# A change to a kernel

A Trainium2 kernel in Tile for eight cores. Each change is traced through the code before it is run; then its result is given, and at the end why.

## The reference

~~~python
import numpy as np
import jax
import jax.numpy as jnp
def _softmax(x, axis=-1):
    return jax.nn.softmax(x, axis=axis)
def _gelu(x):
    return jax.nn.gelu(x, approximate=True)
def _silu(x):
    return jax.nn.silu(x)
def _sigmoid(x):
    return jax.nn.sigmoid(x)
def _layernorm(x, axis=-1, eps=1e-05):
    m = jnp.mean(x, axis=axis, keepdims=True)
    v = jnp.var(x, axis=axis, keepdims=True)
    return (x - m) / jnp.sqrt(v + eps)
def _scatter_add(tgt, idx, src, axis=0):
    return tgt.at[idx].add(src)
def _segment_sum(src, seg, n):
    return jax.ops.segment_sum(src, seg, n)
kernel_name = 'mk_prb_d1_jaxref_r4_da2450'
def setup_float32(seed: int=0):
    np.random.seed(seed)
    _w = jnp.asarray
    def _L0_attn_setup():
        import jax, jax.numpy as jnp
        import numpy as np
        EMBED_DIM = 256
        NUM_HEADS = 16
        HEAD_DIM = EMBED_DIM // NUM_HEADS
        def _sinusoid_pos_emb(seq_len, dim):
            pos = jnp.arange(seq_len, dtype=jnp.float32)
            idx = jnp.arange(dim // 2, dtype=jnp.float32)
            inv_freq = 1.0 / 10000.0 ** (2.0 * idx / dim)
            ang = pos[:, None] * inv_freq[None, :]
            return jnp.concatenate([jnp.sin(ang), jnp.cos(ang)], axis=-1)
        def _relative_shift(x):
            b, h, s, _ = x.shape
            x = jnp.pad(x, ((0, 0), (0, 0), (0, 0), (1, 0)))
            x = x.reshape(b, h, s + 1, s)
            return x[:, :, 1:, :].reshape(b, h, s, s)
        key = jax.random.key(0)
        ks = jax.random.split(key, 12)
        D = EMBED_DIM
        sc = 1.0 / np.sqrt(D)
        inp = {'x': jax.random.normal(ks[0], (2, 512, D), dtype=jnp.float32)}
        for i, name in enumerate(['Wq', 'Wk', 'Wv', 'Wp', 'Wo']):
            inp[name] = jax.random.normal(ks[1 + i], (D, D), dtype=jnp.float32) * sc
            inp['b' + name[1].lower()] = jnp.zeros((D,), dtype=jnp.float32)
        inp['u'] = jax.random.normal(ks[6], (1, NUM_HEADS, 1, HEAD_DIM), dtype=jnp.float32) * 0.05
        inp['v'] = jax.random.normal(ks[7], (1, NUM_HEADS, 1, HEAD_DIM), dtype=jnp.float32) * 0.05
        return inp
    _L0_attn_in = _L0_attn_setup()
    def _L0_ffn_setup():
        import jax, jax.numpy as jnp
        import numpy as np
        N, T, D = (4, 1024, 256)
        NUM_EXPERTS = 8
        EXPERT_CAP = 2.0
        MLP_RATIO = 4
        HIDDEN = MLP_RATIO * D
        key = jax.random.key(0)
        k1, k2, k3, k4 = jax.random.split(key, 4)
        x = jax.random.normal(k1, (N, T, D), dtype=jnp.float32)
        gate_w = jax.random.truncated_normal(k2, -2.0, 2.0, (D, NUM_EXPERTS), dtype=jnp.float32) * 0.02
        w1 = jax.random.normal(k3, (NUM_EXPERTS, D, HIDDEN), dtype=jnp.float32) * 0.02
        w2 = jax.random.normal(k4, (NUM_EXPERTS, HIDDEN, D), dtype=jnp.float32) * 0.02
        return {'x': x, 'gate_w': gate_w, 'w1': w1, 'w2': w2}
    _L0_ffn_in = _L0_ffn_setup()
    _d = {'L0_attn_x': _L0_attn_in['x'], 'L0_attn_Wq': _L0_attn_in['Wq'], 'L0_attn_bq': _L0_attn_in['bq'], 'L0_attn_Wk': _L0_attn_in['Wk'], 'L0_attn_bk': _L0_attn_in['bk'], 'L0_attn_Wv': _L0_attn_in['Wv'], 'L0_attn_bv': _L0_attn_in['bv'], 'L0_attn_Wp': _L0_attn_in['Wp'], 'L0_attn_bp': _L0_attn_in['bp'], 'L0_attn_Wo': _L0_attn_in['Wo'], 'L0_attn_bo': _L0_attn_in['bo'], 'L0_attn_u': _L0_attn_in['u'], 'L0_attn_v': _L0_attn_in['v'], 'L0_ffn_gate_w': _L0_ffn_in['gate_w'], 'L0_ffn_w1': _L0_ffn_in['w1'], 'L0_ffn_w2': _L0_ffn_in['w2']}
    _x0 = _d['L0_attn_x']
    _d['L0_attn_x'] = jax.random.normal(jax.random.fold_in(jax.random.key(0), 1), (32, 512, 256), dtype=_x0.dtype)
    del _x0
    return _d
def reference_float32(L0_attn_x, L0_attn_Wq, L0_attn_bq, L0_attn_Wk, L0_attn_bk, L0_attn_Wv, L0_attn_bv, L0_attn_Wp, L0_attn_bp, L0_attn_Wo, L0_attn_bo, L0_attn_u, L0_attn_v, L0_ffn_gate_w, L0_ffn_w1, L0_ffn_w2):
    def _L0_attn_ref(x, Wq, bq, Wk, bk, Wv, bv, Wp, bp, Wo, bo, u, v):
        import jax, jax.numpy as jnp
        import numpy as np
        EMBED_DIM = 256
        NUM_HEADS = 16
        HEAD_DIM = EMBED_DIM // NUM_HEADS
        def _sinusoid_pos_emb(seq_len, dim):
            pos = jnp.arange(seq_len, dtype=jnp.float32)
            idx = jnp.arange(dim // 2, dtype=jnp.float32)
            inv_freq = 1.0 / 10000.0 ** (2.0 * idx / dim)
            ang = pos[:, None] * inv_freq[None, :]
            return jnp.concatenate([jnp.sin(ang), jnp.cos(ang)], axis=-1)
        def _relative_shift(x):
            b, h, s, _ = x.shape
            x = jnp.pad(x, ((0, 0), (0, 0), (0, 0), (1, 0)))
            x = x.reshape(b, h, s + 1, s)
            return x[:, :, 1:, :].reshape(b, h, s, s)
        B, S, D = x.shape
        H, P = (NUM_HEADS, HEAD_DIM)
        def heads(t):
            return t.reshape(B, S, H, P).transpose(0, 2, 1, 3)
        q = heads(x @ Wq + bq)
        k = heads(x @ Wk + bk)
        val = heads(x @ Wv + bv)
        pos = _sinusoid_pos_emb(S, D) @ Wp + bp
        pos = pos.reshape(S, H, P).transpose(1, 0, 2)
        content_score = jnp.einsum('bhsp,bhtp->bhst', q + u, k)
        pos_score = jnp.einsum('bhsp,htp->bhst', q + v, pos)
        pos_score = _relative_shift(pos_score)
        score = (content_score + pos_score) / jnp.sqrt(jnp.float32(P))
        weights = jax.nn.softmax(score, axis=-1)
        out = jnp.einsum('bhst,bhtp->bhsp', weights, val)
        out = out.transpose(0, 2, 1, 3).reshape(B, S, D)
        return out @ Wo + bo
    def _L0_ffn_ref(x, gate_w, w1, w2):
        import jax, jax.numpy as jnp
        import numpy as np
        N, T, D = (4, 1024, 256)
        NUM_EXPERTS = 8
        EXPERT_CAP = 2.0
        MLP_RATIO = 4
        HIDDEN = MLP_RATIO * D
        x = x.astype(jnp.float32)
        n, t, d = x.shape
        k = int(EXPERT_CAP * t / NUM_EXPERTS)
        scores = jnp.einsum('ntd,de->nte', x, gate_w)
        probs = jax.nn.softmax(scores, axis=-1)
        probs = jnp.transpose(probs, (0, 2, 1))
        g, m = jax.lax.top_k(probs, k)
        xin = jax.vmap(lambda xb, mb: xb[mb])(x, m)
        h = jax.nn.gelu(jnp.einsum('nekd,edf->nekf', xin, w1))
        h = jnp.einsum('nekf,efd->nekd', h, w2)
        weighted = g[..., None] * h
        flat_idx = (m + jnp.arange(n, dtype=m.dtype)[:, None, None] * t).reshape(-1)
        out = jnp.zeros((n * t, d), dtype=jnp.float32).at[flat_idx].add(weighted.reshape(-1, d))
        out = out.reshape(n, t, d)
        return out.astype(jnp.bfloat16)
    x = L0_attn_x
    xn = _layernorm(x, axis=-1)
    x = x + _L0_attn_ref(xn, L0_attn_Wq, L0_attn_bq, L0_attn_Wk, L0_attn_bk, L0_attn_Wv, L0_attn_bv, L0_attn_Wp, L0_attn_bp, L0_attn_Wo, L0_attn_bo, L0_attn_u, L0_attn_v) + _L0_ffn_ref(xn, L0_ffn_gate_w, L0_ffn_w1, L0_ffn_w2)
    return x
_drawn_inputs = setup_float32
def setup_float32(seed=0):
    import zlib
    import numpy as np
    out = dict(_drawn_inputs(seed))
    spreads = {'L0_attn_bq': (0.0, 0.747),
     'L0_attn_bk': (0.0, 0.8),
     'L0_attn_bv': (0.0, 0.1),
     'L0_attn_bp': (0.0, 0.8),
     'L0_attn_bo': (0.0, 0.1)}
    factors = {'L0_attn_u': 8.0, 'L0_attn_v': 8.0}
    for name, (base, spread) in spreads.items():
        noise = np.random.default_rng([zlib.crc32(name.encode()), seed]).standard_normal(out[name].shape)
        drawn = base * np.exp(spread * noise) if base else spread * noise
        out[name] = jnp.asarray(drawn.astype(out[name].dtype))
    for name, factor in factors.items():
        out[name] = (out[name] * factor).astype(out[name].dtype)
    return out
def setup_inputs():
    return {k: jnp.asarray(v).astype(jnp.bfloat16) for k, v in setup_float32(0).items()}
def reference(**inputs):
    out = reference_float32(**{k: v.astype(jnp.float32) for k, v in inputs.items()})
    return jax.tree.map(lambda v: v.astype(jnp.bfloat16), out)
~~~

## The kernel

This version passes the check below.

~~~python
import numpy as np
import ml_dtypes
import concourse.bass as bass
from concourse import mybir
BF = mybir.dt.bfloat16
F32 = mybir.dt.float32
U16 = mybir.dt.uint16
ACTF = mybir.ActivationFunctionType
ALU = mybir.AluOpType
AX = mybir.AxisListType
NF = 44
KHI = 33
NR = 2 * NF - 1
NP = 88
EPS = 1e-5
def input_shard_spec():
    return {"L0_attn_x": (("core_a", "core_b", "hbm"), None, None)}
def _tables():
    idx = np.arange(128.0)
    w = 10000.0 ** (-2 * idx / 256)
    fr = np.concatenate([np.linspace(0, w[KHI], NF - KHI), w[:KHI]])
    mm = np.arange(512.0)
    E = np.concatenate([np.sin(mm[:, None] * w), np.cos(mm[:, None] * w)], 1)
    m = mm - 255.5
    B = np.concatenate([np.cos(m[:, None] * fr), np.sin(m[:, None] * fr[1:])], 1)
    M = np.linalg.lstsq(B, E, rcond=1e-13)[0]
    def tab(a):
        a = a[:, None] * fr
        return np.concatenate([np.cos(a), np.sin(a[:, 1:])], 1).T
    j = np.arange(512.0)
    EL = np.zeros((96, 512))
    EU = np.zeros((96, 512))
    EL[:NR] = tab(j - 0.5)
    EU[:NR] = tab(j - 512.5)
    EL[NP] = 1.0
    EU[NP + 1] = 1.0
    b = (j[None, :] - 256.0) * fr[:, None]
    CS = np.zeros((96, 2, 512))
    CS[:NF, 0] = np.cos(b)
    CS[NF:NR, 0] = np.cos(b[1:])
    CS[:NF, 1] = -np.sin(b)
    CS[NF:NR, 1] = np.sin(b[1:])
    MX = np.zeros((256, 194))
    MX[:, :NR] = M.T
    MX[:, 96 + 1:96 + NF] = M[NF:].T
    MX[:, 96 + NF:96 + NR] = M[1:NF].T
    em1 = np.concatenate([np.cos(-256.5 * fr), np.sin(-256.5 * fr[1:])])
    MX[:, 192] = M.T @ em1
    BPI = np.zeros((1, 194))
    BPI[0, 0] = 1.0
    BPI[0, 192] = 1.0
    return EL, EU, CS, MX, BPI
def _bf(a):
    return np.ascontiguousarray(a).astype(ml_dtypes.bfloat16)
def kernel(tc, ins, outs):
    nc = tc.nc
    PS = bass.MemoryType.PSUM
    DR = bass.MemoryType.DRAM
    out = outs[0]
    xin_d = ins["L0_attn_x"]
    EL, EU, CS, MX, BPI = _tables()
    p = np.arange(128)
    ident = np.eye(128)
    iota = np.tile(np.arange(128.0)[None], (128, 1))
    mxh = _bf(MX).astype(np.float64)
    mxl = MX - mxh
    mxp = np.zeros((128, 2, 2, 194))
    for d in range(2):
        mxp[:, d, 0] = mxh[128 * d:128 * d + 128]
        mxp[:, d, 1] = mxl[128 * d:128 * d + 128]
    hm = np.zeros((128, 2, 16))
    for hf in range(2):
        for r in range(128):
            hm[r, hf, hf * 8 + r // 16] = 1.0
    bpi = np.zeros((128, 194))
    bpi[0] = BPI[0]
    c16_np = np.concatenate([ident, iota + 1.0, hm.reshape(128, -1)], 1)
    mxc_np = np.concatenate([mxp.reshape(128, -1), bpi], 1)
    O_ID, O_IO, O_HM = 0, 128, 256
    O_BP = 4 * 194
    c32_np = np.concatenate(
        [ident, ((p // 16) % 2 == 0)[:, None], ((p // 16) % 2 == 1)[:, None], p[:, None] + 1, (p != 127)[:, None]], 1
    ).astype(np.float32)
    etab_np = np.zeros((128, 4, 512))
    etab_np[0:96] = np.concatenate([EL[:, None], EU[:, None], CS], 1)
    mask_np = np.ascontiguousarray((p[:, None] > p[None, :126] + 1).astype(np.uint16))
    c16_d = nc.inline_tensor(_bf(c16_np), name="c16")
    mxc_d = nc.inline_tensor(_bf(mxc_np), name="mxc")
    c32_d = nc.inline_tensor(np.ascontiguousarray(c32_np), name="c32")
    zr_d = nc.inline_tensor(_bf(np.zeros((32, 4 * 514))), name="zrows")
    et_d = nc.inline_tensor(_bf(etab_np), name="etab")
    mk_d = nc.inline_tensor(mask_np, name="umask")
    vec, act, pool, pe, sp = nc.vector, nc.scalar, nc.gpsimd, nc.tensor, nc.sync
    with (
        tc.tile_pool(name="keep", bufs=1) as keep,
        tc.tile_pool(name="dram", bufs=1, space=DR) as dram,
    ):
        x_sb = keep.tile([128, 16, 256], BF, name="x_sb")
        for b in range(4):
            sp.dma_start(out=x_sb[:, 4 * b:4 * b + 4, :],
                         in_=xin_d[b].rearrange("(t p) d -> p t d", p=128))
        c32 = keep.tile([128, 132], F32, name="c32t")
        act.dma_start(out=c32[:], in_=c32_d[:])
        c16 = keep.tile([128, c16_np.shape[1]], BF, name="c16t")
        act.dma_start(out=c16[:], in_=c16_d[:])
        idb = c16[:, O_ID:O_ID + 128]
        iot = c16[:, O_IO:O_IO + 128]
        id32 = c32[:, 0:128]
        def wload(name, n, eng):
            t = keep.tile([128, 2, n], BF, name=name.lower() + "_w")
            eng.dma_start(out=t[:], in_=ins["L0_" + name].rearrange("(c p) n -> p c n", p=128))
            return t
        gw = wload("ffn_gate_w", 8, act)
        cols_b = keep.tile([128, 5, 2], BF, name="cols_b")
        for i, nm in enumerate(["attn_bq", "attn_bk", "attn_bv"]):
            pool.dma_start(out=cols_b[:, i, :], in_=ins["L0_" + nm].rearrange("(c p) -> p c", p=128))
        for i, nm in enumerate(["attn_u", "attn_v"]):
            pool.dma_start(out=cols_b[:, 3 + i, :],
                           in_=ins["L0_" + nm].rearrange("a h b q -> (a h b q)").rearrange("(c p) -> p c", p=128))
        wq = wload("attn_Wq", 256, sp)
        wk = wload("attn_Wk", 256, sp)
        wv = wload("attn_Wv", 256, sp)
        wp = wload("attn_Wp", 256, sp)
        wo = wload("attn_Wo", 256, sp)
        brow = keep.tile([1, 2, 256], BF, name="brow")
        sp.dma_start(out=brow[:, 0, :], in_=ins["L0_attn_bp"].rearrange("(a n) -> a n", a=1))
        sp.dma_start(out=brow[:, 1, :], in_=ins["L0_attn_bo"].rearrange("(a n) -> a n", a=1))
        umask = keep.tile([128, 126], U16, name="umask_t")
        sp.dma_start(out=umask[:], in_=mk_d[:])
        cst = keep.tile([96, 2, 512], BF, name="cst")
        sp.dma_start(out=cst[:], in_=et_d[0:96, 2:4, :])
        NG = 8
        KL = [keep.tile([128, 4, 512], BF, name=f"KL{i}") for i in range(2)]
        KU = [keep.tile([128, 4, 512], BF, name=f"KU{i}") for i in range(2)]
        GX = [keep.tile([128, 4, 514], BF, name=f"GX{i}") for i in range(NG)]
        PT = [keep.tile([128, 8 + 2048], BF, name=f"PT{i}") for i in range(3)]
        xn = keep.tile([128, 16, 256], BF, name="xn")
        qvT = keep.tile([128, 2, 2048], BF, name="qvT")
        V = keep.tile([128, 16, 16, 17], BF, name="V")
        EV = keep.tile([128, 16, 16, 17], BF, name="EV")
        E = keep.tile([128, 16, 16], BF, name="E")
        h2 = keep.tile([128, 4, 8, 256], BF, name="h2")
        pT = keep.tile([128, 4, 4, 8], F32, name="pT")
        pTb = keep.tile([128, 4, 4, 8], BF, name="pTb")
        posT = keep.tile([128, 4, 32], F32, name="posT")
        sdc = keep.tile([128, 16, 16], F32, name="sdc")
        ATz = keep.tile([128, 2, 2, 192], BF, name="ATz")
        bo_r = keep.tile([1, 256], BF, name="bo_r")
        ones = keep.tile([128, 128], BF, name="ones")
        vec.memset(ones[:], 1.0)
        qu_d = dram.tile([256, 2048], BF, name="qu_d")
        k_d = dram.tile([256, 2048], BF, name="k_d")
        pos_d = dram.tile([32, 512], BF, name="pos_d")
        y_d = [dram.tile([128, 1024], BF, name=f"y_d{b}") for b in range(3)]
        r_d = [dram.tile([8, 128 * 1024], BF, name=f"r_d{b}") for b in range(3)]
        with (
            tc.tile_pool(name="pro", bufs=1) as pro,
            tc.tile_pool(name="prt", bufs=3) as prt,
            tc.tile_pool(name="pps", bufs=3, space=PS) as pps,
            tc.tile_pool(name="pps1", bufs=1, space=PS) as pps1,
        ):
            warm = pro.tile([128, 1], F32, name="warm")
            act.activation(warm[:], ones[:, 0:1], ACTF.Exp)
            mxc = pro.tile([128, mxc_np.shape[1]], BF, name="mxc_t")
            sp.dma_start(out=mxc[:], in_=mxc_d[:])
            mhalf = pro.tile([128, 16], F32, name="mhalf")
            pool.memset(mhalf[:], -0.5)
            mv = pro.tile([128, 16, 2], F32, name="mv")
            rstd = pro.tile([128, 16], F32, name="rstd")
            xT = pro.tile([128, 2, 2048], BF, name="xT")
            xnT = pro.tile([128, 2, 2048], BF, name="xnT")
            man = tc.manual_schedule(engines={mybir.EngineType.DVE, mybir.EngineType.Pool})
            man.__enter__()
            cols = pro.tile([128, 5, 2], F32, name="cols")
            pool.tensor_copy(cols[:], cols_b[:])
            bqu = pro.tile([128, 2], F32, name="bqu")
            bqv = pro.tile([128, 2], F32, name="bqv")
            pool.tensor_tensor(bqu[:], cols[:, 0, :], cols[:, 3, :], op=ALU.add)
            pool.tensor_tensor(bqv[:], cols[:, 0, :], cols[:, 4, :], op=ALU.add)
            def flip(src, dst, b):
                for d in range(2):
                    tp = pps.tile([128, 512], BF, name="tp", tag="tp", bufs=2)
                    for t in range(4):
                        pe.transpose(tp[:, t * 128:(t + 1) * 128],
                                     src[:, 4 * b + t, d * 128:(d + 1) * 128], idb)
                    act.copy(dst[:, d, b * 512:(b + 1) * 512], tp[:])
            gs = pps1.tile([128, 8], F32, name="gs", tag="m2")
            for d in range(2):
                pe.matmul(gs[:], ones[:], gw[:, d, :], start=(d == 0), stop=(d == 1))
            gss = pro.tile([128, 8], F32, name="gss")
            act.copy(gss[:], gs[:])
            zp = pps1.tile([128, 16, 8], F32, name="zp", tag="m1")
            for b in range(4):
                for t in range(4 * b, 4 * b + 4):
                    st = prt.tile([128, 6], F32, name="st")
                    vec.bn_stats(st[:], x_sb[:, t, :])
                    vec.bn_aggr(mv[:, t, :], st[:])
                bs = slice(4 * b, 4 * b + 4)
                vec.tensor_scalar(rstd[:, bs], mv[:, bs, 1], EPS, None, op0=ALU.add)
                pool.tensor_tensor(rstd[:, bs], rstd[:, bs], mhalf[:, bs], op=ALU.pow)
                flip(x_sb, xT, b)
                for t in range(4 * b, 4 * b + 4):
                    for d in range(2):
                        pe.matmul(zp[:, t, :], xT[:, d, t * 128:(t + 1) * 128], gw[:, d, :],
                                  start=(d == 0), stop=(d == 1))
            mean = mv[:, :, 0]
            z = pro.tile([128, 16, 8], F32, name="z")
            B168 = [128, 16, 8]
            vec.tensor_tensor(z[:], mean.unsqueeze(2).broadcast_to(B168),
                              gss[:].unsqueeze(1).broadcast_to(B168), op=ALU.mult)
            vec.tensor_tensor(z[:], zp[:], z[:], op=ALU.subtract)
            vec.tensor_tensor(z[:], z[:], rstd[:].unsqueeze(2).broadcast_to(B168), op=ALU.mult)
            zm = pro.tile([128, 16], F32, name="zm")
            vec.tensor_reduce(zm[:], z[:], axis=AX.X, op=ALU.max)
            vec.tensor_tensor(z[:], z[:], zm[:].unsqueeze(2).broadcast_to(B168), op=ALU.subtract)
            act.activation(z[:], z[:], ACTF.Exp)
            zs = pro.tile([128, 16], F32, name="zs")
            vec.tensor_reduce(zs[:], z[:], axis=AX.X, op=ALU.add)
            zr = pro.tile([128, 16], F32, name="zr")
            vec.reciprocal(zr[:], zs[:])
            vec.tensor_tensor(pT[:].rearrange("p t b e -> p b t e"), z[:].rearrange("p (b t) e -> p b t e", b=4),
                              zr[:].rearrange("p (b t) -> p b t", b=4).unsqueeze(3).broadcast_to([128, 4, 4, 8]),
                              op=ALU.mult)
            pool.tensor_copy(pTb[:], pT[:])
            pool.memset(V[:, :, :, 16:17], 1.0)
            for i in range(NG):
                pool.memset(GX[i][96:128, :, 0:1], 0.0)
                sp.dma_start(out=GX[i][64:96].rearrange("p h t -> p (h t)"), in_=zr_d[:])
            for i in range(3):
                pool.memset(PT[i][:, 0:8], 0.0)
            ptp = pps1.tile([32, 512], F32, name="ptp", tag="m3")
            for t in range(4):
                pe.transpose(ptp[:, t * 128:(t + 1) * 128], pT[:, t].rearrange("p b e -> p (b e)"), id32)
            pr = pro.tile([32, 512], F32, name="pr")
            act.copy(pr[:], ptp[:])
            one_r = pro.tile([32, 512], F32, name="one_r")
            pool.memset(one_r[:], 1.0)
            quT = pro.tile([128, 2, 2048], BF, name="quT")
            kT = pro.tile([128, 2, 2048], BF, name="kT")
            def project(c):
                cs = slice(c * 512, (c + 1) * 512)
                flip(xn, xnT, c)
                for hf in range(2):
                    hs = slice(hf * 128, (hf + 1) * 128)
                    pq = pps.tile([128, 512], F32, name="pq", tag="pq")
                    for d in range(2):
                        pe.matmul(pq[:], wq[:, d, hs], xnT[:, d, cs], start=(d == 0), stop=(d == 1))
                    act.activation(quT[:, hf, cs], pq[:], ACTF.Identity, bias=bqu[:, hf:hf + 1])
                    act.activation(qvT[:, hf, cs], pq[:], ACTF.Identity, bias=bqv[:, hf:hf + 1])
                    pk = pps.tile([128, 512], F32, name="pk", tag="pq")
                    for d in range(2):
                        pe.matmul(pk[:], wk[:, d, hs], xnT[:, d, cs], start=(d == 0), stop=(d == 1))
                    act.activation(kT[:, hf, cs], pk[:], ACTF.Identity, bias=cols[:, 1, hf:hf + 1])
                    sp.dma_start(out=qu_d[hs, cs], in_=quT[:, hf, cs])
                    sp.dma_start(out=k_d[hs, cs], in_=kT[:, hf, cs])
                for t in range(4 * c, 4 * c + 4, 2):
                    pv = pps.tile([128, 2, 256], F32, name="pv", tag="pq")
                    for k in range(2):
                        for d in range(2):
                            pe.matmul(pv[:, k, :], xnT[:, d, (t + k) * 128:(t + k + 1) * 128], wv[:, d, :],
                                      start=(d == 0), stop=(d == 1))
                    act.copy(V[:, t:t + 2, :, 0:16], pv[:].rearrange("p k (h q) -> p k h q", q=16))
            def pos_proj():
                at_f = pro.tile([128, 2, 193], F32, name="at_f")
                for hf in range(2):
                    pa = pps1.tile([128, 194], F32, name="pa", tag="m2")
                    n = 0
                    for d in range(2):
                        for lo in range(2):
                            o = (d * 2 + lo) * 194
                            pe.matmul(pa[:], wp[:, d, hf * 128:(hf + 1) * 128], mxc[:, o:o + 194],
                                      start=(n == 0), stop=False)
                            n += 1
                    pe.matmul(pa[:], brow[0:1, 0, hf * 128:(hf + 1) * 128], mxc[0:1, O_BP:O_BP + 194],
                              start=False, stop=True)
                    act.copy(at_f[:, hf, :], pa[:, 0:193])
                    for par in range(2):
                        pool.tensor_scalar(ATz[:, hf, par, :], at_f[:, hf, 0:192], c32[:, 128 + par:129 + par], None,
                                           op0=ALU.mult)
                pb = pps1.tile([1, 256], F32, name="pb", tag="m2")
                for d in range(2):
                    pe.matmul(pb[:], cols_b[:, 2, d:d + 1], wo[:, d, :], start=(d == 0), stop=False)
                pe.matmul(pb[:], ones[0:1, 0:1], brow[0:1, 1, :], start=False, stop=True)
                act.copy(bo_r[:], pb[:])
            wk_a = pro.tile([32, 512], F32, name="wk_a")
            m8 = None
            for r in range(16):
                src = ptp if r == 0 else wk_a
                m8 = prt.tile([32, 8], F32, name="m8")
                vec.max(m8[:], src[:])
                vec.tensor_scalar(xn[:, r, :], x_sb[:, r, :], mv[:, r, 0:1], rstd[:, r:r + 1],
                                  op0=ALU.subtract, op1=ALU.mult)
                if r < 15:
                    vec.match_replace(wk_a[:], m8[:], src[:], -1.0)
                if r % 4 == 3:
                    project(r // 4)
                    if r == 3:
                        pos_proj()
            thr = m8[:, 7:8]
            gt = pro.tile([32, 512], F32, name="gt")
            cnt = pro.tile([32, 1], F32, name="cnt")
            vec.tensor_scalar(gt[:], pr[:], thr, 0.0, op0=ALU.is_gt, op1=ALU.add, accum_out=cnt[:])
            eq = pro.tile([32, 512], F32, name="eq")
            vec.tensor_scalar(eq[:], pr[:], thr, None, op0=ALU.is_equal)
            need = pro.tile([32, 1], F32, name="need")
            vec.tensor_scalar(need[:], cnt[:], -1.0, 128.0, op0=ALU.mult, op1=ALU.add)
            ce = pro.tile([32, 512], F32, name="ce")
            vec.tensor_tensor_scan(ce[:], one_r[:], eq[:], 0.0, op0=ALU.mult, op1=ALU.add)
            vec.scalar_tensor_tensor(ce[:], ce[:], need[:], eq[:], op0=ALU.is_le, op1=ALU.mult)
            vec.tensor_tensor(gt[:], gt[:], ce[:], op=ALU.add)
            vec.tensor_tensor_scan(ce[:], one_r[:], gt[:], 0.0, op0=ALU.mult, op1=ALU.add)
            posb = pro.tile([32, 512], BF, name="posb")
            vec.tensor_tensor(posb[:], ce[:], gt[:], op=ALU.mult)
            sp.dma_start(out=pos_d[:], in_=posb[:])
            ptt = pps1.tile([128, 4, 32], BF, name="ptt", tag="m3")
            for t in range(4):
                pe.transpose(ptt[:, t, :], posb[:, t * 128:(t + 1) * 128], idb[0:32, 0:32])
            vec.tensor_copy(posT[:], ptt[:])
            man.__exit__(None, None, None)
            sp.dma_start(out=EV[0:127], in_=V[1:128])
            sp.dma_start(out=EV[127:128, 0:15], in_=V[0:1, 1:16])
            sp.dma_start(out=EV[127:128, 15:16], in_=V[0:1, 15:16])
            prd = pro.tile([128, 2, 2048], BF, name="prd")
            pool.memset(prd[:, :, 2047:2048], 0.0)
            for hf in range(2):
                pool.tensor_tensor(prd[:, hf, 0:2047], quT[:, hf, 0:2047], kT[:, hf, 1:2048], op=ALU.mult)
            psn = pps1.tile([128, 16, 16], F32, name="psn", tag="m1")
            for t in range(16):
                for hf in range(2):
                    pe.matmul(psn[:, t, :], prd[:, hf, t * 128:(t + 1) * 128],
                              c16[:, O_HM + 16 * hf:O_HM + 16 * hf + 16],
                              start=(hf == 0), stop=(hf == 1))
            vec.tensor_scalar(sdc[:], psn[:], 240.0, None, op0=ALU.min)
            act.activation(E[:], sdc[:], ACTF.Exp, scale=0.25)
            E4 = E[:].rearrange("p (b t) h -> p b t h", t=4)[:, :, 3, :]
            pool.tensor_scalar(E4, E4, c32[:, 131:132], None, op0=ALU.mult)
            for t in range(16):
                pool.tensor_tensor(EV[:, t], EV[:, t], E[:, t, :].unsqueeze(2).broadcast_to([128, 16, 17]),
                                   op=ALU.mult)
        with (
            tc.tile_pool(name="at", bufs=2) as at,
            tc.tile_pool(name="psG", bufs=2, space=PS) as psG,
        ):
            steps = [(b, hg, hh) for b in range(4) for hg in range(4) for hh in range(4)]
            N = len(steps)
            state = {}
            def load_q(g):
                b, hg = divmod(g, 4)
                gx = GX[g % NG]
                qsrc = qu_d[hg * 64:hg * 64 + 64, b * 512:(b + 1) * 512].rearrange("(h q) t -> q h t", q=16)
                sp.dma_start(out=gx[96:112, :, 0:512], in_=qsrc)
                sp.dma_start(out=gx[112:128, :, 1:513], in_=qsrc)
            def load_k(g):
                b, hg = divmod(g, 4)
                ksrc = k_d[hg * 64:hg * 64 + 64, b * 512:(b + 1) * 512].rearrange("(h q) t -> q h t", q=16)
                sp.dma_start(out=KL[g % 2][96:112, :, :], in_=ksrc)
                sp.dma_start(out=KU[g % 2][112:128, :, :], in_=ksrc)
            def unit_mm(u):
                g, j = divmod(u, 4)
                b, hg = divmod(g, 4)
                if j == 0:
                    load_q(g)
                pr_, wch = divmod(j, 2)
                if wch == 0:
                    state["tt"] = [at.tile([NP, 2, 512], BF, name=f"tt{i}", tag=f"tt{i}") for i in range(2)]
                gas = []
                for i in range(2):
                    h = hg * 4 + pr_ + 2 * i
                    hf, r0, par = h // 8, 32 * ((h % 8) // 2), h % 2
                    ga = psG.tile([96, 512], F32, name="ga", tag="ga")
                    pe.matmul(ga[:], ATz[r0:r0 + 32, hf, par, wch * 96:wch * 96 + 96],
                              qvT[r0:r0 + 32, hf, b * 512:(b + 1) * 512], start=True, stop=True)
                    gas.append(ga)
                state["ga"] = gas
            def unit_mul(u, i):
                wch = u % 2
                vec.tensor_tensor(state["tt"][i][:, wch, :], state["ga"][i][0:NP, :], cst[0:NP, wch, :], op=ALU.mult)
            def unit_adds(u):
                g, j = divmod(u, 4)
                pr_ = j // 2
                def one(i, tt):
                    pool.tensor_tensor(GX[g % NG][0:NP, pr_ + 2 * i, 0:512], tt[:, 0, :], tt[:, 1, :], op=ALU.add)
                return [lambda i=i, tt=state["tt"][i]: one(i, tt) for i in range(2)]
            def unit(u):
                unit_mm(u)
                unit_mul(u, 0)
                unit_mul(u, 1)
                if u % 2 == 1:
                    for f in unit_adds(u):
                        f()
            adds = []
            PRE = 4 * (NG - 1)
            NU = 64
            nu = 0
            with (
                tc.tile_pool(name="fw", bufs=2) as fw,
                tc.tile_pool(name="fs", bufs=2) as fs,
                tc.tile_pool(name="fps", bufs=1, space=PS) as fps,
                tc.tile_pool(name="fph", bufs=3, space=PS) as fph,
                tc.tile_pool(name="fpo", bufs=2, space=PS) as fpo,
                            ):
                for i in range(2):
                    for h in range(4):
                        sp.dma_start(out=KL[i][:, h, :], in_=et_d[:, 0, :])
                        sp.dma_start(out=KU[i][:, h, :], in_=et_d[:, 1, :])
                for e in range(8):
                    w1 = fw.tile([128, 2, 1024], BF, name="w1")
                    sp.dma_start(out=w1[:], in_=ins["L0_ffn_w1"][e].rearrange("(c p) n -> p c n", p=128))
                    w2 = fw.tile([128, 8, 256], BF, name="w2")
                    sp.dma_start(out=w2[:], in_=ins["L0_ffn_w2"][e].rearrange("(c p) n -> p c n", p=128))
                    sel = fs.tile([128, 4, 4, 128], BF, name="sel")
                    for b in range(4):
                        for t in range(4):
                            vec.tensor_scalar(sel[:, b, t, :], iot, posT[:, t, 8 * b + e:8 * b + e + 1], None,
                                              op0=ALU.is_equal)
                    xi = fs.tile([128, 2, 512], BF, name="xi")
                    for d in range(2):
                        px = fps.tile([128, 512], F32, name="px")
                        for b in range(4):
                            for t in range(4):
                                pe.matmul(px[:, b * 128:(b + 1) * 128], xn[:, 4 * b + t, d * 128:(d + 1) * 128],
                                          sel[:, b, t, :], start=(t == 0), stop=(t == 3))
                        act.copy(xi[:, d, :], px[:])
                    pg = fpo.tile([128, 4], F32, name="pg", tag="po")
                    for b in range(4):
                        for t in range(4):
                            pe.matmul(pg[:, b:b + 1], sel[:, b, t, :], pTb[:, t, b, e:e + 1],
                                      start=(t == 0), stop=(t == 3))
                    g = fs.tile([128, 4], F32, name="g")
                    vec.tensor_copy(g[:], pg[:])
                    hid = fs.tile([128, 8, 512], BF, name="hid")
                    for f in range(8):
                        ph = fph.tile([128, 512], F32, name="ph")
                        for d in range(2):
                            pe.matmul(ph[:], w1[:, d, f * 128:(f + 1) * 128], xi[:, d, :],
                                      start=(d == 0), stop=(d == 1))
                        act.activation(hid[:, f, :], ph[:], ACTF.Gelu_apprx_tanh)
                        if f % 2 == 1 and nu < PRE:
                            unit(nu)
                            nu += 1
                    for b in range(0, 4, 2):
                        po = fpo.tile([128, 2, 256], F32, name="po", tag="po")
                        for k in range(2):
                            for f in range(8):
                                pe.matmul(po[:, k, :], hid[:, f, (b + k) * 128:(b + k + 1) * 128], w2[:, f, :],
                                          start=(f == 0), stop=(f == 7))
                        for k in range(2):
                            vec.tensor_scalar(h2[:, b + k, e, :], po[:, k, :], g[:, b + k:b + k + 1], None,
                                              op0=ALU.mult)
            with (
                tc.tile_pool(name="rc", bufs=1) as rc,
                tc.tile_pool(name="psS", bufs=4, space=PS) as psS,
                tc.tile_pool(name="psU", bufs=1, space=PS) as psU,
                tc.tile_pool(name="psA", bufs=1, space=PS) as psA,
            ):
                every = rc.tile([128, 8, 4, 256], BF, name="ev3")
                def stage_u(n):
                    b, hg, hh = steps[n]
                    if hh == 0:
                        load_k(n // 4)
                    ku, gx = KU[(n // 4) % 2], GX[(n // 4) % NG]
                    U = psU.tile([128, 4, 126], F32, name="U", tag="U")
                    for t in range(4):
                        c = 128 * t
                        pe.matmul(U[:, t, :], ku[:, hh, c:c + 128], gx[:, hh, c + 1:c + 127], start=True, stop=True)
                    state["U", n] = U
                def stage_s(n):
                    b, hg, hh = steps[n]
                    kl, ku, gx = KL[(n // 4) % 2], KU[(n // 4) % 2], GX[(n // 4) % NG]
                    stage_u(n)
                    U = state.pop(("U", n))
                    pt = PT[n % 3]
                    u = PRE + n
                    for t in range(4):
                        c = 128 * t
                        S = psS.tile([128, 512], F32, name="S", tag="S")
                        if t > 0:
                            pe.matmul(S[:, 0:c], ku[:, hh, c:c + 128], gx[:, hh, 1:c + 1], start=True, stop=False,
                                      skip_group_check=True)
                        pe.matmul(S[:, c:512], kl[:, hh, c:c + 128], gx[:, hh, c:512], start=(t == 0), stop=True,
                                  skip_group_check=True)
                        vec.copy_predicated(S[:, c:c + 126], umask[:], U[:, t, :])
                        act.activation(pt[:, 8 + 512 * t:8 + 512 * t + 512], S[:], ACTF.Exp, scale=0.25)
                    if u < NU:
                        unit_mm(u)
                        unit_mul(u, 0)
                        unit_mul(u, 1)
                    if adds:
                        adds.pop(0)()
                    if u < NU and u % 2 == 1:
                        adds.extend(unit_adds(u))
                    pa = pt[:, 7:7 + 129]
                    dg = bass.AP(pa.tensor, pa.offset, [list(pa.ap[0]), [640, 4], [1, 129]])
                    pool.affine_select(dg, dg, [[0, 4], [1, 129]], ALU.not_equal, 0.0, base=0, channel_multiplier=-1)
                def stage_o(n):
                    b, hg, hh = steps[n]
                    h = hg * 4 + hh
                    pt = PT[n % 3]
                    if hh == 0:
                        av = state["av"] = psA.tile([128, 4, 4, 17], F32, name="av", tag="av")
                        for s in range(4):
                            pe.matmul(av[:, s], idb, EV[:, 4 * b + s, 4 * hg:4 * hg + 4, :],
                                      start=(s == 0), stop=False, skip_group_check=True)
                    av = state["av"]
                    for t in range(4):
                        for s in range(4):
                            o = 8 + 512 * t + 128 * s
                            pe.matmul(av[:, s, hh, :], pt[:, o:o + 128], V[:, 4 * b + t, h, :],
                                      start=False, stop=(t == 3), skip_group_check=True)
                    if hh == 3:
                        if hg == 0:
                            state["ctx"] = rc.tile([128, 4, 256], BF, name="ctx", bufs=2)
                        ctx = state["ctx"]
                        rec = at.tile([128, 4, 4], F32, name="rec")
                        vec.reciprocal(rec[:], av[:, :, :, 16])
                        vec.tensor_tensor(
                            ctx[:, :, hg * 64:hg * 64 + 64].rearrange("p s (h q) -> p s h q", q=16),
                            av[:, :, :, 0:16], rec[:].unsqueeze(3).broadcast_to([128, 4, 4, 16]), op=ALU.mult)
                def prep_sel(b):
                    pbc = rc.tile([128, 8, 512], BF, name="pbc", bufs=1)
                    sp.dma_start(out=pbc[:], in_=pos_d[8 * b:8 * b + 8, :].rearrange("(a e) t -> a e t", a=1)
                                 .broadcast_to([128, 8, 512]))
                    selT = rc.tile([128, 8, 512], BF, name="selT", bufs=1)
                    state["pbc"] = pbc
                    state["selT"] = selT
                    state["y"] = rc.tile([128, 4, 256], BF, name="y", bufs=2)
                    state["cT"] = rc.tile([128, 2, 512], BF, name="cT", bufs=2)
                def part_sel(k):
                    vec.tensor_scalar(state["selT"][:, 2 * k:2 * k + 2, :], state["pbc"][:, 2 * k:2 * k + 2, :],
                                      c32[:, 130:131], None, op0=ALU.is_equal)
                def scatter(b, s, po, last):
                    selT = state["selT"]
                    for e in range(8):
                        pe.matmul(po[:], selT[:, e, s * 128:(s + 1) * 128], h2[:, b, e, :], start=(e == 0),
                                  stop=last and e == 7)
                def out_t(b, hf):
                    ctx, cT = state["ctx"], state["cT"]
                    tp = psS.tile([128, 512], BF, name="tpc", tag="S")
                    for s in range(4):
                        pe.transpose(tp[:, s * 128:(s + 1) * 128], ctx[:, s, hf * 128:(hf + 1) * 128], idb)
                    act.copy(cT[:, hf, :], tp[:])
                def out_s(b, s, pre):
                    po = psS.tile([128, 256], F32, name="po2", tag="S")
                    if not pre:
                        scatter(b, s, po, False)
                    cT = state["cT"]
                    for hf in range(2):
                        pe.matmul(po[:], cT[:, hf, s * 128:(s + 1) * 128], wo[:, hf, :], start=(pre and hf == 0),
                                  stop=False)
                    pe.matmul(po[:], ones[0:1, :], bo_r[:], start=False, stop=True)
                    base = state["y0"][:, s, :] if pre else x_sb[:, 4 * b + s, :]
                    vec.tensor_tensor(state["y"][:, s, :], po[:], base, op=ALU.add)
                def pre_s(b, s):
                    if s == 0:
                        state["y0"] = rc.tile([128, 4, 256], F32, name="y0")
                    po = psS.tile([128, 256], F32, name="po2", tag="S")
                    scatter(b, s, po, True)
                    vec.tensor_tensor(state["y0"][:, s, :], po[:], x_sb[:, 4 * b + s, :], op=ALU.add)
                def send(b):
                    y = state["y"]
                    if b < 3:
                        sp.dma_start(out=y_d[b][:], in_=y[:].rearrange("p t d -> p (t d)"))
                        with tc.collective(replica_groups=[list(range(8))], shared_outs=[r_d[b][:]], sems=1) as cc:
                            (recv,) = cc.sems
                            inc = cc.remote_dma_broadcast_einops(
                                r_d[b][:].flatten(), y_d[b][:].flatten(), remote_sem=recv, repeat="R c -> S (R c)")
                            cc.wait_inc(recv, inc, acquire=[r_d[b][:]])
                        for r in range(8):
                            sp.dma_start(out=out[4 * r + b].rearrange("(t p) d -> p t d", p=128),
                                         in_=r_d[b][r].rearrange("(p t d) -> p t d", p=128, t=4))
                        return
                    with tc.collective(replica_groups=[list(range(8))], shared_outs=[every[:]], sems=1) as cc:
                        (recv,) = cc.sems
                        cc.remote_dma_broadcast_einops(
                            every[:].rearrange("p r t d -> p r (t d)"), y[:].rearrange("p t d -> p (t d)"),
                            remote_sem=recv, repeat="R p f -> S p R f")
                        cc.wait_inc(recv, 16, acquire=[every[:]])
                    ov = out.rearrange("(r b) (t p) d -> b p r t d", b=4, p=128)
                    for r in range(8):
                        sp.dma_start(out=ov[b][:, r], in_=every[:, r])
                ET = mybir.EngineType
                with tc.manual_schedule(engines={ET.PE, ET.DVE, ET.Activation, ET.Pool}):
                    todo = []
                    for n in range(N):
                        stage_s(n)
                        if n > 0:
                            stage_o(n - 1)
                        b, k = divmod(n, 16)
                        if k == 0 and b > 0:
                            todo += [lambda b=b, hf=hf: out_t(b - 1, hf) for hf in range(2)]
                            todo += [lambda b=b, s=s: out_s(b - 1, s, False) for s in range(4)]
                            todo += [lambda b=b: send(b - 1)]
                        if k == 7:
                            todo.append(lambda b=b: prep_sel(b))
                            todo += [lambda k=k: part_sel(k) for k in range(4)]
                            if b == 3:
                                todo += [lambda b=b, s=s: pre_s(b, s) for s in range(4)]
                        if todo:
                            todo.pop(0)()
                    stage_o(N - 1)
                    for hf in range(2):
                        out_t(3, hf)
                    for s in range(4):
                        out_s(3, s, True)
                    send(3)
~~~

## The check

Each version is built for the chip and then run in the instruction-level simulator with its race detector on. The run must end, and the outputs must be finite and agree with the reference within bounds. A version can fail by a data race, a semaphore race, a deadlock, NaN or inf, wrong values, a read of memory that it has not written, or a refusal by the build. The simulator fills memory that was never written with NaN and refuses most reads of bytes that still belong to an earlier tile. Tile gives a tile its slot at its first write; tiles of one tag take their slots in the order in which the code first writes them, while other ready work may be reordered; a deadlock over slots is found when the kernel is built.

## Change 1, to the kernel above

~~~diff
--- before.py
+++ after.py
@@ -129,7 +129,7 @@
         sp.dma_start(out=umask[:], in_=mk_d[:])
         cst = keep.tile([96, 2, 512], BF, name="cst")
         sp.dma_start(out=cst[:], in_=et_d[0:96, 2:4, :])
-        NG = 8
+        NG = 11
         KL = [keep.tile([128, 4, 512], BF, name=f"KL{i}") for i in range(2)]
         KU = [keep.tile([128, 4, 512], BF, name=f"KU{i}") for i in range(2)]
         GX = [keep.tile([128, 4, 514], BF, name=f"GX{i}") for i in range(NG)]
@@ -388,7 +388,7 @@
                 if u % 2 == 1:
                     for f in unit_adds(u):
                         f()
-            adds = []
+            adds, stores = [], []
             PRE = 4 * (NG - 1)
             NU = 64
             nu = 0
@@ -411,8 +411,8 @@
                     sel = fs.tile([128, 4, 4, 128], BF, name="sel")
                     for b in range(4):
                         for t in range(4):
-                            vec.tensor_scalar(sel[:, b, t, :], iot, posT[:, t, 8 * b + e:8 * b + e + 1], None,
-                                              op0=ALU.is_equal)
+                            (vec if t % 2 else pool).tensor_scalar(
+                                sel[:, b, t, :], iot, posT[:, t, 8 * b + e:8 * b + e + 1], None, op0=ALU.is_equal)
                     xi = fs.tile([128, 2, 512], BF, name="xi")
                     for d in range(2):
                         px = fps.tile([128, 512], F32, name="px")
@@ -435,7 +435,7 @@
                             pe.matmul(ph[:], w1[:, d, f * 128:(f + 1) * 128], xi[:, d, :],
                                       start=(d == 0), stop=(d == 1))
                         act.activation(hid[:, f, :], ph[:], ACTF.Gelu_apprx_tanh)
-                        if f % 2 == 1 and nu < PRE:
+                        if f in (0, 2, 3, 5, 6) and nu < PRE:
                             unit(nu)
                             nu += 1
                     for b in range(0, 4, 2):
@@ -456,8 +456,8 @@
                 every = rc.tile([128, 8, 4, 256], BF, name="ev3")
                 def stage_u(n):
                     b, hg, hh = steps[n]
-                    if hh == 0:
-                        load_k(n // 4)
+                    if hh == 0 and n + 4 < N:
+                        load_k(n // 4 + 1)
                     ku, gx = KU[(n // 4) % 2], GX[(n // 4) % NG]
                     U = psU.tile([128, 4, 126], F32, name="U", tag="U")
                     for t in range(4):
@@ -565,9 +565,10 @@
                             inc = cc.remote_dma_broadcast_einops(
                                 r_d[b][:].flatten(), y_d[b][:].flatten(), remote_sem=recv, repeat="R c -> S (R c)")
                             cc.wait_inc(recv, inc, acquire=[r_d[b][:]])
-                        for r in range(8):
-                            sp.dma_start(out=out[4 * r + b].rearrange("(t p) d -> p t d", p=128),
-                                         in_=r_d[b][r].rearrange("(p t d) -> p t d", p=128, t=4))
+                        stores.extend(
+                            lambda r=r: sp.dma_start(out=out[4 * r + b].rearrange("(t p) d -> p t d", p=128),
+                                                     in_=r_d[b][r].rearrange("(p t d) -> p t d", p=128, t=4))
+                            for r in range(8))
                         return
                     with tc.collective(replica_groups=[list(range(8))], shared_outs=[every[:]], sems=1) as cc:
                         (recv,) = cc.sems
@@ -581,11 +582,15 @@
                 ET = mybir.EngineType
                 with tc.manual_schedule(engines={ET.PE, ET.DVE, ET.Activation, ET.Pool}):
                     todo = []
+                    load_k(0)
                     for n in range(N):
                         stage_s(n)
                         if n > 0:
                             stage_o(n - 1)
                         b, k = divmod(n, 16)
+                        if k >= 12 or k < 4:
+                            if stores:
+                                stores.pop(0)()
                         if k == 0 and b > 0:
                             todo += [lambda b=b, hf=hf: out_t(b - 1, hf) for hf in range(2)]
                             todo += [lambda b=b, s=s: out_s(b - 1, s, False) for s in range(4)]
~~~

### Trace

1. The diff, hunk by hunk.
 - `NG = 11`: three more `GX` tiles, `[128, 4, 514]` bf16. It also changes `g % NG` and `PRE = 4 * (NG - 1)`, from 28 to 40.
 - `adds, stores = [], []`: a new Python list.
 - `sel` one-hots: even `t` moves to `pool`, odd `t` stays on `vec`.
 - Units in the expert loop: `f in (0, 2, 3, 5, 6)` instead of odd `f`.
 - `stage_u`: `load_k(n // 4 + 1)` under `hh == 0 and n + 4 < N`; buffers `KL`, `KU`.
 - `send`: the eight DRAM stores of `r_d[b]` to `out[4 * r + b]` become closures in `stores`.
 - Main loop: `load_k(0)` in front, and one `stores.pop(0)()` per step when `k >= 12 or k < 4`.

2. Does SBUF still fit? With sizes rounded up to 32 bytes, `keep` comes to 147,296 bytes per partition: eleven `GX` at 4,128 are 45,408, three `PT` are 12,384, `KL` and `KU` together 16,384, `h2` 16,384, `x_sb`, `xn` and `qvT` 8,192 each, `V` and `EV` 8,704 each, the weights 5,120, and the small tiles the rest. The prologue pools add about 59,200 (five 8,192-byte tiles `xT`, `xnT`, `quT`, `kT`, `prd`, several 2,048-byte float rows, `mxc` 1,952, `at_f` 1,568), giving 206,496. The Trainium skill gives about 208 KiB usable, 212,992 bytes, so roughly 6,500 remain. The expert phase is 147,296 + 8,320 + 45,120 = 200,736; the attention phase is 147,296 + 8,320 + 49,152 = 204,768. All three fit.

3. Are the new `GX` tiles initialised? `for i in range(NG)` covers them: the memset of `[96:128, :, 0:1]` and the zero DMA to rows 64 to 95. Adds fill rows 0 to 87 and `load_q` fills rows 96 to 127. Columns read reach at most 511, which both the adds and the two row loads cover, with column 0 of the shifted rows coming from the memset.

4. Does the expert loop make exactly the units that the attention loop expects? Eight experts times five values of `f` is 40 = `PRE`. The first attention unit is `u = PRE + n` = 40 at n = 0, group 10, slot 10, and its `load_q(10)` touches no slot used earlier. At n = 4, u = 44 is group 11, slot 0; slot 0 is read by steps 0 to 3, all emitted. At n = 20, u = 60 is group 15, slot 4, read by steps 16 to 19. The last unit is u = 63 at n = 23, and its adds pop at n = 24 and 25, well before step 60 reads group 15. Each overwrite is traced after the old readers, so Tile's access tracking orders it.

5. Do the `tt` slots survive? With two slots per tag, u = 40 and 41 write the first pair, whose adds are queued at n = 1 and popped at n = 2 and 3. The multiply for u = 44 at n = 4 needs that pair back, and both adds precede it in program order. `PRE` is even, so the parity of u and n still matches.

6. Is the Pool form of `sel` legal? `iot`, `posT` and `sel` are all in SBUF, so the Trainium skill's ban on GPSIMD touching PSUM is not met. Values are integers up to 128, exact in bf16 and fp32. The skill does not say whether `is_equal` is allowed on this engine; the operand pattern matches the kernel's other Pool `tensor_scalar` calls. The matmuls read slices from either writer of one tile, with tracked dependencies. PSUM stays at 2 + 1 + 3 + 2 = 8 banks in this phase.

7. Does the early K load overwrite a live buffer? At n = 0, `load_k(1)` fills `KL[1]` and `KU[1]`, which hold only tables. At n = 4, `load_k(2)` fills index 0, whose readers are the matmuls of steps 0 to 3; every K read is inside `stage_s`, already emitted. At n = 56, `load_k(15)` fills index 1, last read by steps 52 to 55. At n = 60 the guard is 64 < 64, false. `load_k(0)` precedes step 0 and follows the table DMAs into the same rows. Every group is loaded once.

8. Do the closures hold the right batch? `r=r` fixes the rank, and `b` is the local parameter of each `send` call. So the closures pushed by `send(2)` store `out[4 * r + 2]` from `r_d[2][r]`.

9. Are all closures called? At k = 0 of b > 0, `todo` gets two `out_t`, four `out_s` and one `send`: seven items, one popped per step from k = 0, provided the list was empty. The items queued at k = 7 take steps k = 7 to 11 (five items), so it is empty. Hence `send(b - 1)` runs at k = 6: n = 22, 38 and 54.

10. Pops after each send. After n = 22: n = 28 to 31 (k = 12 to 15) and n = 32 to 35 (k = 0 to 3), eight pops. After n = 38: n = 44 to 51, eight pops. After n = 54: n = 60 to 63, four pops, and then `range(N)` ends. `stores` still holds r = 4, 5, 6, 7.

11. Does any later line drain them? After the loop come `stage_o(N - 1)`, `out_t(3, hf)`, `out_s(3, s, True)` and `send(3)`. With b = 3 that call skips the `stores` branch and writes only `ov[b][:, r]`, which is batch 3 of each rank. No line pops `stores`. So `out[18]`, `out[22]`, `out[26]` and `out[30]` never receive a DMA instruction at all; these closures emit nothing.

12. Weighing. The ring of eleven, the K prefetch and the unit count close. The missing four stores are certain on every schedule, being decided while the Python runs. No instruction reads the missing rows on chip, so the run can end; the output then holds its unwritten fill, NaN, in four of 32 rows, and the finiteness test should meet it first. Zero-filled outputs would instead give wrong values. The forecast is a failure by NaN in the output, with Pool's `is_equal` a small build risk ahead of it.

Verdict before the run: it produces NaN or inf (chance of passing: 3 in 100).

### Result

The version gave wrong values.

~~~text
AssertionError: relative error 3.535340e-01 > 2e-2
assert 0.35353402658771477 < 0.02
~~~

## Trying a fix

Steps 10 and 11 found it: four rows of 32 lack stores; left at zero, they give about sqrt(4/32) = 0.35355, beside the reported 0.353534, not step 12's NaN. `stores` must be drained; doing so after the loop keeps the chosen step window.

~~~diff
--- before.py
+++ after.py
@@ -603,4 +603,6 @@
                         if todo:
                             todo.pop(0)()
+                    while stores:
+                        stores.pop(0)()
                     stage_o(N - 1)
                     for hf in range(2):
~~~

The drain issues `out[18]`, `out[22]`, `out[26]` and `out[30]`, so all 24 deferred stores are emitted. They read `r_d[2]` after its `wait_inc` and before `send(3)`, as the loop's four pops do, and need no tile or semaphore of a new kind. `todo` gets nine items at n = 55 and ends empty at n = 63; `adds` is empty too. An error this close to sqrt(1/8) leaves little room for another wrong value; a race of the four added stores is the remaining risk. Chance of passing: 94 in 100.

The patched version passed the check.

The run confirms that the drained list cures the fault: all the rows are stored and the check passes, though the patched version was not run on a chip. Nothing of the change is undone; the last four stores are just emitted together after the loop instead of one per step. Widening the window to `k >= 8 or k < 4` would give eight pops at n = 56 to 63.

## Why change 1 failed

The rule comes from the code: a queued closure emits nothing until it is called, so each push needs as many pops behind it. Before the change the direct `sp.dma_start` calls in `send` protected these rows. That the unwritten rows read as zero is inferred from the size of the error. A chip would be harmed too: its program lacks those stores.

The trace in hindsight. Steps 9 to 11 found the cause with the right counts. Step 12 went wrong on the outcome: "the output then holds its unwritten fill, NaN". It carried the NaN fill over to the kernel's output tensor, though the check's line on that fill speaks of memory in general and does not name `out`. The run reached the comparison with a finite error, so that fill does not describe this tensor here. The step did name the other branch, "Zero-filled outputs would instead give wrong values", but ranked it second.

The other worry in step 12, Pool's `is_equal` as a build risk, did not materialise: the failing version was built and ran to a comparison, and the patched version, which keeps that line, passed.

To carry over. When direct stores become closures popped on chosen loop steps, count the pops left after the last push and look for a drain after the loop. An output region that is never stored may come back finite, so expect wrong values unless the output's fill is known to be NaN.
